# A change to a kernel

A Trainium2 kernel in raw Bass. Each change is traced through the code before it is run; then its result is given, and at the end why.

## The inputs

From the reference program:

~~~python
kernel_name = 'mk_xattn_ffn_d1_seqx_r8_7afb2b'
~~~

The reference program's inputs, by name, type and shape:

~~~text
x: float32 [4, 512, 128]
ctx_1024: float32 [4, 77, 128]
L0_xattn_Wq: float32 [128, 128]
L0_xattn_bq: float32 [128]
L0_xattn_Wk: float32 [128, 128]
L0_xattn_bk: float32 [128]
L0_xattn_Wv: float32 [128, 128]
L0_xattn_bv: float32 [128]
L0_ffn_w1: float32 [8, 512, 128]
L0_ffn_w2: float32 [8, 128, 256]
L0_ffn_router_w: float32 [8, 128]
~~~

## The kernel

This version passes the check below. Parts that the changes do not touch are left out, as marked.

~~~python
import concourse.bass as bass
from concourse import mybir
from contextlib import ExitStack
def xattn_moe_kernel(
    nc: bass.Bass,
    x_rows: bass.AP,
    x_cols: bass.AP,
    first_pack: bass.AP,
    wq_rows: bass.AP,
    later_pack: bass.AP,
    bv_row: bass.AP,
    w1_cols: bass.AP,
    w2_cols: bass.AP,
    out: bass.AP,
):
# ... lines 16 to 19 left out
    u32 = mybir.dt.uint32
    ALU = mybir.AluOpType
    ACT = mybir.ActivationFunctionType
    AX = mybir.AxisListType
    P = 128
    D = 128
    T = 512
    J = T // P
    B = x_cols.shape[1] // T
    N = B * J
# ... lines 30 to 36 stand in the diff
    EARLY = 2
    MOST = E * (P - 1)
    NT_ALL = (B * 2 * T + MOST) // P
    NT_EARLY = ((EARLY + 1) * 2 * T + MOST) // P
    NSPARE = NT_ALL - B * 2 * T // P
    AFTER = [EARLY, EARLY + 1, B]
    FULL = [-(-(n * 2 * T - MOST) // P) // 2 * 2 for n in AFTER[:-1]]
    NT = [FULL[0], FULL[1] - FULL[0], NT_ALL - FULL[1]]
    G = len(NT)
    FIRST = [sum(NT[:g]) for g in range(G)]
# ... lines 47 to 50 left out
    W = D + 1
# ... lines 52 to 58 left out
    def tiles_of(q):
        g = group_of_pair(q)
        i = q - PFIRST[g]
        return [FIRST[g] + t for t in range(2 * i, min(2 * i + 2, NT[g]))]
    def end_of(q):
        return tiles_of(q)[-1] + 1
    def pair_of(k):
        return next(q for q in range(PAIRS) if k in tiles_of(q))
    NX = 10
    NY = 4
# ... lines 69 to 76 stand in the diff
    with ctx, nc.allow_low_precision(reason="sums of whole numbers below 2**24, kept as integers"):
        def sb(name, shape, dt=fp32):
            return ctx.enter_context(nc.sbuf_tensor(name, shape, dt))
        def sem(name):
            return ctx.enter_context(nc.semaphore(name))
# ... lines 82 to 88 stand in the diff
        wrT = fpack[:, KEYS + D + 2:KEYS + D + 2 + E]
        at = (B - 1) * KEYS
        wv_rows = lpack[:, at:at + D]
        bv_col = lpack[:, at + D:at + D + 1]
        wv_ext = lpack[:, at + D + 1:at + D + 1 + XW]
        u_cols = lpack[:, LP:LP + E]
        def context(a, z):
            return fpack[:, a:z] if z <= KEYS else lpack[:, a - KEYS:z - KEYS]
        x = sb("x", [P, N, XW])
        xT = sb("xT", [D, B, T])
# ... lines 99 to 101 left out
        ident = sb("ident", [P, P])
        centre = sb("centre", [P, P])
        ones = sb("ones", [P, P])
        ones_b = sb("ones_b", [P, P], bf16)
        before_f = sb("before_f", [P, P])
        before_b = sb("before_b", [P, P], bf16)
        half_neg = sb("half_neg", [P, J])
        zeros = sb("zeros", [P, NSPARE * W])
        iota_e = sb("iota_e", [P, E])
        tile_no = sb("tile_no", [P, 1])
        tile_row = sb("tile_row", [P, 1])
        under = sb("under", [P, SEG, SEG])
        jumps = sb("jumps", [P, G, 2, SEG])
        act_warm = sb("act_warm", [P, 1])
        wq_mean = sb("wq_mean", [D, 1])
        wq_scaled = sb("wq_scaled", [D, D])
        wq_c = sb("wq_c", [D, D])
        bq_rep = sb("bq_rep", [D, P])
        bv_rep = sb("bv_rep", [D, KEYS])
        kT = sb("kT", [D, B * KEYS])
        m = sb("m", [D, B, SC])
        wr_c = m[:, 0, KEYS:SC]
        cbias = sb("cbias", [P, B * KEYS])
        vb = sb("vb", [KEYS, XW])
        v = sb("v", [KEYS, B, XV])
        st = sb("st", [P, N, 6])
        mv = sb("mv", [P, N, 2])
        veps = sb("veps", [P, N])
        rstd = sb("rstd", [P, N])
        attn = sb("attn", [P, N, KEYS])
        nmax = sb("nmax", [P, N])
# ... lines 133 to 140 stand in the diff
        inv = sb("inv", [P, N])
        near = sb("near", [P, N])
        step = sb("step", [P, 3, N])
        xn2 = sb("xn2", [P, N, 2, W])
        srt = sb("srt", [P, N, E])
        sel = sb("sel", [P, N, E], u32)
        pick = sb("pick", [P, B, 2, J + 1, E], bf16)
        row0 = sb("row0", [P, B + 1, E])
        row0_127 = sb("row0_127", [P, E])
        slot_e = sb("slot_e", [P, B, J, E])
# ... lines 151 to 175 left out
        dist = sb("dist", [P, N, E])
        dist_r = sb("dist_r", [P, N, E])
        tanh_h = sb("tanh_h", [P, N, E])
        den = sb("den", [P, N, E])
        rden = sb("rden", [P, N, E])
        prob = sb("prob", [P, N, E])
        psum_e = sb("psum_e", [P, N])
        rpsum = sb("rpsum", [P, N])
        comb = sb("comb", [P, N, 2])
# ... lines 185 to 193 left out
        part2 = sb("part2", [P, N, D])
        res = sb("res", [P, B, J, D])
        x_sorted = nc.dram_tensor("x_sorted", (ROWS, W), fp32).ap()
        y_tok = nc.dram_tensor("y_tok", (2 * N * P, D), fp32).ap()
        bank = [ctx.enter_context(nc.psum_tensor(f"bank{i}", [P, T], fp32)) for i in range(8)]
        h_ps, xT_ps, yT_ps, o_ps = bank[0:2], bank[2], bank[3], bank[4]
        k_ps, w_ps, m_ps, cb_ps = bank[0], bank[1], bank[2], bank[3]
# ... lines 201 to 205 left out
        def v_of(i):
            return v_ps[0:KEYS, 0:2 * XW] if i == 0 else w_ps[0:KEYS, P:P + 2 * XW]
# ... lines 208 to 211 left out
        s_fpack, s_wq, s_lpack, s_bv = sem("s_fpack"), sem("s_wq"), sem("s_lpack"), sem("s_bv")
        s_rows = [sem(f"s_rows{b}") for b in range(B)]
        s_cols = [sem(f"s_cols{b}") for b in range(B)]
        s_w1 = [sem(f"s_w1_{i}") for i in range(E // W_PACK)]
        s_w2 = sem("s_w2")
        s_spare, s_pads, s_zeros0 = sem("s_spare"), sem("s_pads"), sem("s_zeros0")
        s_ident0, s_ident, s_ones, s_vones, s_before0, s_before1, s_before, s_onesb, s_iota = (
            sem("s_ident0"), sem("s_ident"), sem("s_ones"), sem("s_vones"), sem("s_before0"), sem("s_before1"),
            sem("s_before"), sem("s_onesb"), sem("s_iota"))
        s_under0, s_under, s_pad, s_zeros, s_weight0, s_weight, s_homes = (
            sem("s_under0"), sem("s_under"), sem("s_pad"), sem("s_zeros"), sem("s_weight0"), sem("s_weight"),
            sem("s_homes"))
        s_wqmean, s_wqc, s_bqrep, s_bvrep, s_centre = (
            sem("s_wqmean"), sem("s_wqc"), sem("s_bqrep"), sem("s_bvrep"), sem("s_centre"))
        s_k_ps, s_k, s_wr_ps, s_wr, s_u_ps, s_u, s_bvw = (
            sem("s_k_ps"), sem("s_k"), sem("s_wr_ps"), sem("s_wr"), sem("s_u_ps"), sem("s_u"), sem("s_bvw"))
        s_m_ps, s_m, s_cb_ps, s_cb, s_v_ps, s_v = (
            sem("s_m_ps"), sem("s_m"), sem("s_cb_ps"), sem("s_cb"), sem("s_v_ps"), sem("s_v"))
        s_w1hi, s_w1lo = sem("s_w1hi"), sem("s_w1lo")
        s_half, s_st, s_mv, s_veps, s_rstd = (
            sem("s_half"), sem("s_st"), sem("s_mv"), sem("s_veps"), sem("s_rstd"))
        s_sc_ps, s_xw, s_score, s_nmax, s_exp, s_rsum = (
# ... lines 234 to 241 stand in the diff
        s_full, s_rest, s_fillr, s_rowtab, s_tab_ps, s_tab = (
            sem("s_full"), sem("s_rest"), sem("s_fillr"), sem("s_rowtab"), sem("s_tab_ps"), sem("s_tab"))
        s_scat = [sem(f"s_scat{b}") for b in range(B)]
        s_dist, s_distr, s_tanh, s_den, s_rden, s_prob, s_psum, s_rpsum, s_comb = (
            sem("s_dist"), sem("s_distr"), sem("s_tanh"), sem("s_den"), sem("s_rden"), sem("s_prob"), sem("s_psum"),
            sem("s_rpsum"), sem("s_comb"))
        s_xt = [sem(f"s_xt{i}") for i in range(NX)]
        s_xT_ps, s_xh, s_xl, s_h, s_sg, s_y = (
            sem("s_xT_ps"), sem("s_xh"), sem("s_xl"), sem("s_h"), sem("s_sg"), sem("s_y"))
        s_yT_ps, s_yT, s_o, s_ob = sem("s_yT_ps"), sem("s_yT"), sem("s_o"), sem("s_ob")
        s_back = [sem(f"s_back{i}") for i in range(NOB)]
        s_ga = [sem(f"s_ga{b}") for b in range(B - 1)]
        s_half_ga = [sem(f"s_half_ga{h}") for h in range(2)]
        s_part, s_part2, s_res, s_out = sem("s_part"), sem("s_part2"), sem("s_res"), sem("s_out")
# ... lines 256 to 260 left out
        KEY_PARTS = [(0, KEYS), (KEYS, B * KEYS)]
# ... lines 262 to 275 left out
        def _(sp):
# ... lines 277 to 312 left out
            sp.dma_start(lpack[:, 0:LP], later_pack).then_inc(s_lpack, 16)
            sp.dma_start(vb[:, 0:D], bv_row.to_broadcast([KEYS, D])).then_inc(s_bv, 16)
# ... lines 315 to 326 left out
            for g in range(G):
# ... lines 328 to 335 left out
                if g == 0:
                    fill_pads(sp, 0, SP_FILLS)
# ... lines 338 to 345 left out
        def _(pool):
# ... lines 347 to 355 left out
            nc.gpsimd.memset(v[:, :, XW:XV], 1.0).then_inc(s_vones, 1)
# ... lines 357 to 379 left out
                           allow_small_or_imprecise_dtypes=True).then_inc(s_iota, 1)
            nc.gpsimd.iota(xn2[:].bitcast(i32)[:, :, :, D].rearrange("p (b j) c -> p b j c", j=J),
                           pattern=[[2 * J * P, B], [2, J], [1, 2]], base=0, channel_multiplier=2 * J
                           ).then_inc(s_homes, 1)
            def first_norm(b):
                r = slice(b * J, (b + 1) * J)
                pool.wait_ge(s_mv, J * (b + 1))
                nc.gpsimd.tensor_scalar(veps[:, r], mv[:, r, 1], EPS, None, ALU.add).then_inc(s_veps, 1)
                pool.wait_ge(s_half, 1)
# ... lines 389 to 396 stand in the diff
                pool.wait_ge(s_homes, 1)
                pool.wait_ge(s_slots, b + 1)
                for j in range(J):
                    pool.wait_ge(s_xn, b * J + j + 1)
                    i = c * J + j
                    nc.gpsimd.indirect_dma_start(
                        out=x_sorted, out_offset=bass.IndirectOffsetOnAxis(ap=slots[:, b, i:i + 1], axis=0),
                        in_=xn2[:, b * J + j, c, :], in_offset=None,
                        bounds_check=ROWS - 1).then_inc(s_scat[b], 16)
            def send_back(q):
                pool.wait_ge(s_ob, q + 1)
                for i in range(len(tiles_of(q))):
                    nc.gpsimd.indirect_dma_start(
                        out=y_tok, out_offset=bass.IndirectOffsetOnAxis(ap=xt[:, q % NX, i, D:W].bitcast(u32), axis=0),
                        in_=ob[:, q % NOB, i, :], in_offset=None,
                        bounds_check=2 * N * P - 1, oob_is_err=False).then_inc(s_back[q % NOB], 16)
# ... lines 413 to 415 left out
            first_norm(3)
            second_norm()
            scatter(0, 0)
            scatter(0, 1)
            for b in range(1, B):
                scatter(b, 0)
                scatter(b, 1)
            for q in range(PAIRS):
                send_back(q)
        @block.scalar
        def _(act):
            act.wait_ge(s_ones, 1)
            nc.scalar.activation(act_warm[:], ones[:, 0:1], ACT.Exp)
            act.wait_ge(s_before1, 1)
            nc.scalar.activation(before_b[:], before_f[:], ACT.Copy).then_inc(s_before, 1)
            def move_k(i):
                a, z = KEY_PARTS[i]
                act.wait_ge(s_k_ps, i + 1)
                nc.scalar.activation(kT[:, a:z], k_ps[:, a:z], ACT.Identity, bias=bk).then_inc(s_k, 1)
            def move_m(i):
                a, z = KEY_PARTS[i]
                b0, b1 = a // KEYS, z // KEYS
                act.wait_ge(s_m_ps, i + 1)
                nc.scalar.activation(m[:, b0:b1, 0:KEYS], m_ps[:, a:z].rearrange("p (b k) -> p b k", k=KEYS),
                                     ACT.Copy).then_inc(s_m, 1)
            def move_cb(i):
                a, z = KEY_PARTS[i]
                act.wait_ge(s_cb_ps, i + 1)
                nc.scalar.activation(cbias[:, a:z], cb_ps[:, a:z], ACT.Copy).then_inc(s_cb, 1)
# ... lines 445 to 453 stand in the diff
                    nc.scalar.activation(attn[:, n, :], attn[:, n, :], ACT.Exp, bias=nmax[:, n:n + 1]
                                         ).then_inc(s_exp, 1)
            def move_eT(b):
                act.wait_ge(s_eT_ps, b + 1)
                nc.scalar.activation(eT[:, b, :], eT_ps[0:KEYS, :], ACT.Copy).then_inc(s_eT, 1)
            def round_w1(e):
                act.wait_ge(s_w1[e // W_PACK], 16)
                at = e * 4 * F
                nc.scalar.activation(w1[:, at:at + 2 * F], w1_raw[:, e, :], ACT.Copy).then_inc(s_w1hi, 1)
# ... lines 463 to 472 stand in the diff
                act.wait_ge(s_distr, 1)
                nc.scalar.activation(tanh_h[:], dist_r[:], ACT.Tanh, scale=0.5).then_inc(s_tanh, 1)
            def load_half(h):
                rows = y_tok[(B - 1) * 2 * J * P:, :].rearrange("(p i) d -> p i d", p=P)
                act.dma_start(ga[:, B - 1, h * J:(h + 1) * J, :], rows[:, h * J:(h + 1) * J, :]
                              ).then_inc(s_half_ga[h], 16)
            def scale_half(h):
                act.wait_ge(s_half_ga[h], 16)
                for j in range(2 * h, 2 * h + 2):
                    n = (B - 1) * J + j
                    nc.scalar.activation(part2[:, n, :], ga[:, B - 1, 2 * j + 1, :], ACT.Copy, scale=comb[:, n, 1:2]
                                         ).then_inc(s_part2, 1)
            def scale_second(b):
                act.wait_ge(s_ga[b], 16)
                act.wait_ge(s_comb, 1)
                for j in range(J):
                    n = b * J + j
                    nc.scalar.activation(part2[:, n, :], ga[:, b, 2 * j + 1, :], ACT.Copy, scale=comb[:, n, 1:2]
                                         ).then_inc(s_part2, 1)
            def round_x(q):
# ... lines 493 to 496 left out
                nc.scalar.activation(xhT[:, q % 2, 0:n, :], xT_ps[:, 0:n * P].rearrange("p (n t) -> p n t", n=n),
                                     ACT.Copy).then_inc(s_xh, 1)
            def silu(k):
                act.wait_ge(s_h, k + 1)
                if k >= NSG:
                    act.wait_ge(s_y, k - NSG + 1)
                nc.scalar.activation(sg[:, k % NSG, :], h_ps[k % 2][:, 0:F], ACT.Silu).then_inc(s_sg, 1)
            def move_yT(q):
                act.wait_ge(s_yT_ps, q + 1)
                if q >= 2:
                    act.wait_ge(s_o, q - 1)
                n = len(tiles_of(q))
                nc.scalar.activation(yT[:, q % 2, 0:n, :], yT_ps[:, 0:n * F].rearrange("p (n f) -> p n f", n=n),
                                     ACT.Copy).then_inc(s_yT, 1)
# ... lines 511 to 548 stand in the diff
                    silu(k)
                if q >= 1:
                    move_yT(q - 1)
                if q + 1 < PAIRS:
# ... lines 553 to 558 stand in the diff
                    router_tanh()
            for b in range(1, B - 1):
                scale_second(b)
            for i in range(NOB):
                act.wait_ge(s_back[i], back(PAIRS, i))
            for h in range(2):
                load_half(h)
            for h in range(2):
                scale_half(h)
        @block.vector
        def _(dve):
            nc.vector.memset(ones[:], 1.0).then_inc(s_ones, 1)
            def first_stats(b):
                dve.wait_ge(s_rows[b], 16)
                for n in range(b * J, (b + 1) * J):
                    nc.vector.bn_stats(st[:, n, :], x[:, n, 0:D]).then_inc(s_st, 1)
                for n in range(b * J, (b + 1) * J):
                    dve.wait_ge(s_st, n + 1)
                    nc.vector.bn_aggr(mv[:, n, :], st[:, n, :]).then_inc(s_mv, 1)
            def centre_wq():
# ... lines 579 to 581 left out
                nc.vector.tensor_scalar(wq_scaled[:], wq[:], 1.0 / D, None, ALU.mult, ALU.add,
                                        accum_out=wq_mean[:]).then_inc(s_wqmean, 1)
                dve.wait_ge(s_wqmean, 1)
                nc.vector.tensor_scalar(wq_c[:], wq[:], wq_mean[:], None, ALU.subtract).then_inc(s_wqc, 1)
                dve.wait_ge(s_fpack, 16)
                dve.wait_ge(s_ones, 1)
                nc.vector.tensor_scalar(bq_rep[:], ones[:], bq, None, ALU.mult).then_inc(s_bqrep, 1)
            def move_wr():
                dve.wait_ge(s_wr_ps, 1)
                nc.vector.tensor_copy(m[:, :, KEYS:SC], w_ps[:, 0:E].unsqueeze(1).to_broadcast([D, B, E])
                                      ).then_inc(s_wr, 1)
            def rep_bv():
                dve.wait_ge(s_lpack, 16)
                nc.vector.tensor_scalar(bv_rep[:], ones[:, 0:KEYS], bv_col, None, ALU.mult).then_inc(s_bvrep, 1)
# ... lines 596 to 605 stand in the diff
            def scores(b):
                dve.wait_ge(s_sc_ps, b + 1)
                dve.wait_ge(s_rstd, b + 1)
                dve.wait_ge(s_cb, 1 if b == 0 else 2)
                for j in range(J):
                    n = b * J + j
                    last = nc.vector.scalar_tensor_tensor(
                        out=attn[:, n, :], in0=sc_of(b)[:, j * SC:j * SC + KEYS], scalar=rstd[:, n:n + 1],
                        in1=cbias[:, b * KEYS:(b + 1) * KEYS], op0=ALU.mult, op1=ALU.add)
                last.then_inc(s_score, 1)
            def score_max(b):
                dve.wait_ge(s_score, b + 1)
                r = slice(b * J, (b + 1) * J)
                nc.vector.tensor_reduce(nmax[:, r], attn[:, r, :], AX.X, ALU.max, negate=True).then_inc(s_nmax, 1)
            def attend(b):
                dve.wait_ge(s_av, b + 1)
                n = b * J
                sums = av_ps[:, 0:(J - 1) * XV].rearrange("p (j v) -> p j v", v=XV)[:, :, XW:XV]
                nc.vector.reciprocal(rsum[:, n:n + J - 1].unsqueeze(2), sums).then_inc(s_rsum, 1)
# ... lines 625 to 630 stand in the diff
                        out=x2[:, n + j, :], in0=av_of(b, j)[:, 0:XW], scalar=rsum[:, n + j:n + j + 1],
                        in1=x[:, n + j, :], op0=ALU.mult, op1=ALU.add).then_inc(s_x2, 1)
# ... lines 633 to 642 stand in the diff
                chosen = sel[:, b * J:(b + 1) * J, 0:2].rearrange("p j c -> p c j")
                nc.vector.tensor_tensor(pick[:, b, :, 0:J, :],
# ... lines 645 to 661 stand in the diff
                r = slice(b * J, (b + 1) * J)
                done = 3 * (b - 1)
                dve.wait_ge(s_near, b)
                nc.vector.tensor_tensor(step[:, 0, r], near[:, r], near[:, r], ALU.mult).then_inc(s_step, 1)
                dve.wait_ge(s_step, done + 1)
                nc.vector.tensor_tensor(step[:, 1, r], step[:, 0, r], veps2[:, r], ALU.mult).then_inc(s_step, 1)
                dve.wait_ge(s_step, done + 2)
                nc.vector.tensor_scalar(step[:, 2, r], step[:, 1, r], -0.5, 1.5, ALU.mult, ALU.add).then_inc(s_step, 1)
                dve.wait_ge(s_step, done + 3)
                nc.vector.tensor_tensor(rstd2[:, r], step[:, 2, r], near[:, r], ALU.mult).then_inc(s_rstd2, 1)
# ... lines 672 to 678 stand in the diff
                dve.wait_ge(s_iota, 1)
                if b >= 1:
                    dve.wait_ge(s_row0, b)
                nc.vector.tensor_tensor(slot_e[:, b, :, :], pos_of(b)[:, 0:J, :],
                                        row0[:, b, :].unsqueeze(1).to_broadcast([P, J, E]), ALU.add).then_inc(s_slote, 1)
                nc.vector.tensor_tensor(row0[:, b + 1, :], pos_of(b)[:, J, :], row0[:, b, :], ALU.add
                                        ).then_inc(s_row0, 1)
                dve.wait_ge(s_slote, b + 1)
                nc.vector.tensor_tensor(slot_p[:, b, :, :, :], pick[:, b, :, 0:J, :],
                                        slot_e[:, b, :, :].unsqueeze(1).to_broadcast([P, 2, J, E]),
                                        ALU.mult).then_inc(s_slotp, 1)
                dve.wait_ge(s_slotp, b + 1)
                nc.vector.tensor_reduce(slots[:, b, :].rearrange("p (c j) -> p c j", c=2), slot_p[:, b, :, :, :],
                                        AX.X, ALU.add).then_inc(s_slots, 1)
            def tile_rows(g, n_of, r_of, m):
                done = 9 * g
                dve.wait_ge(s_under, 1)
                nc.vector.tensor_tensor(ahead_p[:, g, 0:m, 0:m], n_of.unsqueeze(1).to_broadcast([P, m, m]),
                                        under[:, 0:m, 0:m], ALU.mult).then_inc(s_rowtab, 1)
                dve.wait_ge(s_rowtab, done + 1)
                nc.vector.tensor_reduce(ahead[:, g, 0:m], ahead_p[:, g, 0:m, 0:m], AX.X, ALU.add).then_inc(s_rowtab, 1)
                dve.wait_ge(s_rowtab, done + 2)
                nc.vector.tensor_tensor(end[:, g, 0:m], ahead[:, g, 0:m], n_of, ALU.add).then_inc(s_rowtab, 1)
                nc.vector.scalar_tensor_tensor(out=off[:, g, 0:m], in0=ahead[:, g, 0:m], scalar=-float(P), in1=r_of,
                                               op0=ALU.mult, op1=ALU.add).then_inc(s_rowtab, 1)
                dve.wait_ge(s_rowtab, done + 4)
                nc.vector.tensor_scalar(off[:, g, m:m + 1], end[:, g, m - 1:m], -float(P), float(SPARE_ROW), ALU.mult,
                                        ALU.add).then_inc(s_rowtab, 1)
# ... lines 707 to 711 left out
                nc.vector.scalar_tensor_tensor(out=behind[:, g, :, 0:m],
                                               in0=end[:, g, 0:m].unsqueeze(1).to_broadcast([P, 2, m]),
                                               scalar=tile_no[:], in1=jumps[:, g, :, 0:m], op0=ALU.is_le,
                                               op1=ALU.mult).then_inc(s_rowtab, 1)
                dve.wait_ge(s_rowtab, done + 7)
                nc.vector.tensor_reduce(sums[:, g, :], behind[:, g, :, 0:m], AX.X, ALU.add).then_inc(s_rowtab, 1)
                dve.wait_ge(s_rowtab, done + 8)
                nc.vector.scalar_tensor_tensor(out=row_col[:, g:g + 1], in0=sums[:, g, 0:1], scalar=off[:, g, 0:1],
                                               in1=tile_row[:], op0=ALU.add, op1=ALU.add).then_inc(s_rowtab, 1)
# ... lines 721 to 725 left out
            def full_tiles(g):
                done = 4 * g
                dve.wait_ge(s_row0, AFTER[g])
                nc.vector.tensor_tensor(cnt_i[:, g, :], row0[:, AFTER[g], :], row0[:, 0, :], ALU.subtract
                                        ).then_inc(s_full, 1)
                dve.wait_ge(s_full, done + 1)
                nc.vector.tensor_scalar(full[:, g, :], cnt_i[:, g, :], 7, None, ALU.logical_shift_right
                                        ).then_inc(s_full, 1)
                dve.wait_ge(s_full, done + 2)
                n_of, r_of = full[:, 0, :], row0[:, 0, :]
                if g >= 1:
                    nc.vector.tensor_tensor(n_full[:], full[:, g, :], taken[:, g - 1, :], ALU.subtract
                                            ).then_inc(s_full, 1)
                    nc.vector.scalar_tensor_tensor(out=r_full[:], in0=taken[:, g - 1, :], scalar=float(P),
                                                   in1=row0[:, 0, :], op0=ALU.mult, op1=ALU.add).then_inc(s_full, 1)
                    done = done + 2
                    dve.wait_ge(s_full, done + 2)
                    n_of, r_of = n_full[:], r_full[:]
                tile_rows(g, n_of, r_of, E)
                nc.vector.tensor_scalar(left[:, g, :], ahead[:, g, 0:E], -1.0, float(NT[g]), ALU.mult, ALU.add
                                        ).then_inc(s_full, 1)
                dve.wait_ge(s_full, done + 3)
                if g == 0:
                    nc.vector.scalar_tensor_tensor(out=taken[:, 0, :], in0=left[:, 0, :], scalar=0.0, in1=n_of,
                                                   op0=ALU.max, op1=ALU.min).then_inc(s_full, 1)
                    done = done - 1
                else:
                    nc.vector.tensor_scalar(cnt_up[:], cnt_i[:, g, :], float(P - 1), None, ALU.add).then_inc(s_full, 1)
                    nc.vector.scalar_tensor_tensor(out=new[:, g, :], in0=left[:, g, :], scalar=0.0, in1=n_of,
                                                   op0=ALU.max, op1=ALU.min).then_inc(s_full, 1)
                    dve.wait_ge(s_full, done + 5)
                    nc.vector.tensor_tensor(taken[:, g, :], new[:, g, :], taken[:, g - 1, :], ALU.add
                                            ).then_inc(s_full, 1)
                    done = done + 1
                dve.wait_ge(s_full, done + 5)
# ... lines 761 to 763 left out
            def rest_sizes():
# ... lines 765 to 773 left out
                nc.vector.scalar_tensor_tensor(out=r_seg[:, 0:E], in0=taken[:, G - 2, :], scalar=float(P),
                                               in1=row0[:, 0, :], op0=ALU.mult, op1=ALU.add).then_inc(s_rest, 1)
                nc.vector.scalar_tensor_tensor(out=r_seg[:, E:SEG], in0=low[:], scalar=float(P), in1=row0[:, 0, :],
                                               op0=ALU.mult, op1=ALU.add).then_inc(s_rest, 1)
# ... lines 778 to 780 left out
            def split_w1(e):
                dve.wait_ge(s_w1[e // W_PACK], 16)
                dve.wait_ge(s_w1hi, e + 1)
                at = e * 4 * F
                nc.vector.tensor_tensor(w1[:, at + 2 * F:at + 4 * F], w1_raw[:, e, :],
                                        w1[:, at:at + 2 * F].bitcast(fp32), ALU.subtract).then_inc(s_w1lo, 1)
            def weigh_a():
                dve.wait_ge(s_srt, N)
                dve.wait_ge(s_rstd2, B)
                nc.vector.tensor_tensor(dist[:], srt[:], srt[:, :, 0:1].to_broadcast([P, N, E]), ALU.subtract
                                        ).then_inc(s_dist, 1)
                dve.wait_ge(s_dist, 1)
                nc.vector.tensor_tensor(dist_r[:], dist[:], bcast(rstd2[:], E), ALU.mult).then_inc(s_distr, 1)
            def weigh_b():
                dve.wait_ge(s_tanh, 1)
                nc.vector.tensor_scalar(den[:], tanh_h[:], -1.0, 1.0, ALU.mult, ALU.add).then_inc(s_den, 1)
# ... lines 797 to 799 left out
                nc.vector.scalar_tensor_tensor(out=prob[:], in0=tanh_h[:], scalar=1.0, in1=rden[:], op0=ALU.add,
                                               op1=ALU.mult).then_inc(s_prob, 1)
                dve.wait_ge(s_prob, 1)
                nc.vector.tensor_reduce(psum_e[:], prob[:], AX.X, ALU.add).then_inc(s_psum, 1)
# ... lines 804 to 806 left out
                nc.vector.tensor_tensor(comb[:], prob[:, :, 0:2], bcast(rpsum[:], 2), ALU.mult).then_inc(s_comb, 1)
            def add_first(b):
                dve.wait_ge(s_ga[b], 16)
                dve.wait_ge(s_comb, 1)
                for j in range(J):
                    n = b * J + j
                    nc.vector.scalar_tensor_tensor(out=part1[:, n, :], in0=ga[:, b, 2 * j, :], scalar=comb[:, n, 0:1],
                                                   in1=x2[:, n, 0:D], op0=ALU.mult, op1=ALU.add).then_inc(s_part, 1)
            def combine(b):
                add_first(b)
                for j in range(J):
                    n = b * J + j
                    dve.wait_ge(s_part, n + 1)
                    nc.vector.scalar_tensor_tensor(out=res[:, b, j, :], in0=ga[:, b, 2 * j + 1, :],
                                                   scalar=comb[:, n, 1:2], in1=part1[:, n, :], op0=ALU.mult,
                                                   op1=ALU.add).then_inc(s_res, 1)
            def combine_scaled(b):
# ... lines 824 to 826 left out
                nc.vector.tensor_tensor(res[:, b, :, :], part1[:, b * J:(b + 1) * J, :], part2[:, b * J:(b + 1) * J, :],
                                        ALU.add).then_inc(s_res, J)
            def combine_half(h):
                dve.wait_ge(s_half_ga[h], 16)
                n = (B - 1) * J + 2 * h
                for j in range(2 * h, 2 * h + 2):
                    i = (B - 1) * J + j
                    nc.vector.scalar_tensor_tensor(out=part1[:, i, :], in0=ga[:, B - 1, 2 * j, :],
                                                   scalar=comb[:, i, 0:1], in1=x2[:, i, 0:D], op0=ALU.mult, op1=ALU.add
# ... lines 836 to 838 left out
                nc.vector.tensor_tensor(res[:, B - 1, 2 * h:2 * h + 2, :], part1[:, n:n + 2, :], part2[:, n:n + 2, :],
                                        ALU.add).then_inc(s_res, 2)
# ... lines 841 to 847 left out
            def multiply(k):
# ... lines 849 to 851 left out
                nc.vector.tensor_tensor(y[:, k % NY, :], h_ps[k % 2][:, F:2 * F], sg[:, k % NSG, :],
                                        ALU.mult).then_inc(s_y, 1)
# ... lines 854 to 860 left out
            centre_wq()
            move_wr()
            first_stats(0)
            rep_bv()
            scores(0)
            score_max(0)
            move_u()
            first_stats(1)
            move_v(0)
# ... lines 870 to 880 stand in the diff
            score_max(2)
# ... lines 882 to 920 stand in the diff
                    multiply(k)
                if q + 1 < PAIRS:
                    split_x(q + 1)
                for k in tiles[1:]:
                    multiply(k)
# ... lines 926 to 935 stand in the diff
                if q == TANH_AT - 1:
                    weigh_a()
                if q == TANH_AT + 1:
                    weigh_b()
            combine(0)
            for b in range(1, B - 1):
                combine_scaled(b)
            for h in range(2):
                combine_half(h)
        @block.tensor
        def _(pe):
# ... lines 947 to 962 left out
                nc.tensor.matmul(cb_ps[:, a:z], bq_rep[:], kT[:, a:z], start=True, stop=True).then_inc(s_cb_ps, 1)
            def centre_router():
                pe.wait_ge(s_centre, 1)
                nc.tensor.matmul(w_ps[:, 0:E], centre[:], wrT, start=True, stop=True).then_inc(s_wr_ps, 1)
            def route_values():
                pe.wait_ge(s_wr, 1)
                nc.tensor.matmul(w_ps[:, E:2 * E], wv_rows, wr_c, start=True, stop=True).then_inc(s_u_ps, 1)
                pe.wait_ge(s_bvrep, 1)
                nc.tensor.matmul(w_ps[0:KEYS, 2 * E:3 * E], bv_rep[:], wr_c, start=True, stop=True).then_inc(s_u_ps, 1)
# ... lines 972 to 977 stand in the diff
                last.then_inc(s_v_ps, 1)
            def score(b):
                pe.wait_ge(s_cols[b], 16)
                pe.wait_ge(s_m, 1 if b == 0 else 2)
                pe.wait_ge(s_wr, 1)
                if b == 2:
                    pe.wait_ge(s_k, 2)
                if b == 3:
                    pe.wait_ge(s_slote, 1)
                    pe.wait_ge(s_row0, 1)
                    pe.wait_ge(s_x2, J)
# ... lines 989 to 992 left out
            def transpose_attn(b):
                if b >= 1:
                    pe.wait_ge(s_eT, b)
                for j in range(J):
                    pe.wait_ge(s_exp, b * J + j + 1)
                    last = nc.tensor.transpose(eT_ps[0:KEYS, j * P:(j + 1) * P], attn[:, b * J + j, :], ident[:])
                last.then_inc(s_eT_ps, 1)
            def weigh_values(b):
# ... lines 1001 to 1004 left out
                if b >= 1:
                    pe.wait_ge(s_x2, J * b)
# ... lines 1007 to 1082 left out
            pe.wait_ge(s_lpack, 16)
# ... lines 1084 to 1118 left out
            pe.wait_ge(s_x2, B * J)
            pe.wait_ge(s_w1lo, E)
            pe.wait_ge(s_w2, 16)
            for q in range(-1, PAIRS + 1):
                tiles = tiles_of(q) if 0 <= q < PAIRS else []
                for k in tiles[:1]:
                    expand(q, k, experts[k])
                if q >= 1:
                    transpose_y(q - 1)
                if q + 1 < PAIRS:
                    transpose_rows(q + 1)
                for k in tiles[1:]:
                    expand(q, k, experts[k])
                if 0 <= q < PAIRS - 1:
# ... lines 1133 to 1139 stand in the diff
def kernel(**inputs):
    import numpy as np
    import concourse.bacc as bacc
    from concourse.bass_utils import run_bass_kernel_spmd
    x = np.asarray(inputs["x"])
    context = np.asarray(inputs["ctx_1024"])
    B, T, D = x.shape
    w1 = np.asarray(inputs["L0_ffn_w1"])
    w2 = np.asarray(inputs["L0_ffn_w2"])
    E = w1.shape[0]
    P = 128
# ... lines 1151 to 1175 left out
~~~

## The check

Each version is built for the chip and then run in the instruction-level simulator with its race detector on. The run must end, and the outputs must be finite and agree with the reference within bounds. A version can fail by a data race, a semaphore race, a deadlock, NaN or inf, wrong values, a read of memory that it has not written, or a refusal by the build. The simulator fills memory that was never written with NaN and refuses most reads of bytes that still belong to an earlier tile.

## Change 1, to the kernel above

~~~diff
--- before.py
+++ after.py
@@ -30,7 +30,8 @@
     E = w1_cols.shape[1] // (4 * P)
     F = w2_cols.shape[1] // (E * D) * P
     KEYS = first_pack.shape[1] - D - 2 - E
-    XW = D + E
+    XE = D + E
+    XW = XE + 1
     XV = XW + 1
     SC = KEYS + E
     EPS = 1e-5
@@ -69,8 +70,8 @@
     NSG = 3
     NOB = 10
     W_PACK = 2
-    SP_FILLS = 2
-    TABLES_AT = 2
+    SP_FILLS = 4
+    TABLES_AT = 3
     TANH_AT = PFIRST[2] + 2
     EARLY_PAIRS = pair_of(NT_EARLY - 1) + 1
     ctx = ExitStack()
@@ -82,7 +83,7 @@
         fpack = sb("fpack", [D, KEYS + D + 2 + E])
         wq = sb("wq", [D, D])
         LP = (B - 1) * KEYS + D + 1 + D
-        lpack = sb("lpack", [D, LP + E])
+        lpack = sb("lpack", [D, LP + E + 1])
         wkT = fpack[:, KEYS:KEYS + D]
         bk = fpack[:, KEYS + D:KEYS + D + 1]
         bq = fpack[:, KEYS + D + 1:KEYS + D + 2]
@@ -133,8 +134,8 @@
         rsum = sb("rsum", [P, N])
         eT = sb("eT", [KEYS, B, T])
         x2 = sb("x2", [P, N, XW])
-        st2 = sb("st2", [P, N, 6])
-        mv2 = sb("mv2", [P, N, 2])
+        square = sb("square", [P, D])
+        ssq = sb("ssq", [P, N])
         veps2 = sb("veps2", [P, N])
         rstd2 = sb("rstd2", [P, N])
         nbias2 = sb("nbias2", [P, N])
@@ -234,8 +235,8 @@
             sem("s_sc_ps"), sem("s_xw"), sem("s_score"), sem("s_nmax"), sem("s_exp"), sem("s_rsum"))
         s_eT_ps, s_eT, s_av, s_x2 = sem("s_eT_ps"), sem("s_eT"), sem("s_av"), sem("s_x2")
         s_inv, s_near, s_step = sem("s_inv"), sem("s_near"), sem("s_step")
-        s_st2, s_mv2, s_veps2, s_rstd2, s_nb2, s_xn = (
-            sem("s_st2"), sem("s_mv2"), sem("s_veps2"), sem("s_rstd2"), sem("s_nb2"), sem("s_xn"))
+        s_ssq, s_sums, s_xsum, s_veps2, s_rstd2, s_nb2, s_xn = (
+            sem("s_ssq"), sem("s_sums"), sem("s_xsum"), sem("s_veps2"), sem("s_rstd2"), sem("s_nb2"), sem("s_xn"))
         s_srt, s_sel, s_pick, s_pos, s_slote, s_row0, s_slotp, s_slots = (
             sem("s_srt"), sem("s_sel"), sem("s_pick"), sem("s_pos"), sem("s_slote"), sem("s_row0"), sem("s_slotp"),
             sem("s_slots"))
@@ -389,8 +390,9 @@
                 pool.wait_ge(s_veps, b + 1)
                 nc.gpsimd.tensor_tensor(rstd[:, r], veps[:, r], half_neg[:], ALU.pow).then_inc(s_rstd, 1)
             def second_norm():
-                pool.wait_ge(s_mv2, J)
-                nc.gpsimd.tensor_scalar(veps2[:, 0:J], mv2[:, 0:J, 1], EPS, None, ALU.add).then_inc(s_veps2, 1)
+                pool.wait_ge(s_ssq, J)
+                nc.gpsimd.tensor_scalar(veps2[:, 0:J], ssq[:, 0:J], float(D) ** -3, EPS, ALU.mult, ALU.add
+                                        ).then_inc(s_veps2, 1)
                 pool.wait_ge(s_veps2, 1)
                 nc.gpsimd.tensor_tensor(rstd2[:, 0:J], veps2[:, 0:J], half_neg[:], ALU.pow).then_inc(s_rstd2, 1)
             def scatter(b, c):
@@ -445,9 +447,25 @@
             def move_xw(b):
                 act.wait_ge(s_score, b + 1)
                 act.wait_ge(s_rows[b], 16)
-                nc.scalar.activation(x[:, b * J:(b + 1) * J, D:XW],
+                nc.scalar.activation(x[:, b * J:(b + 1) * J, D:XE],
                                      sc_of(b)[:, 0:J * SC].rearrange("p (j s) -> p j s", s=SC)[:, :, KEYS:SC],
                                      ACT.Copy).then_inc(s_xw, 1)
+            def sum_values():
+                act.wait_ge(s_lpack, 16)
+                nc.scalar.activation(square[:], wv_ext[:, 0:D], ACT.Copy, scale=-1.0, accum_out=wv_ext[:, XE:XW]
+                                     ).then_inc(s_sums, 1)
+                act.wait_ge(s_bv, 16)
+                nc.scalar.activation(square[0:KEYS, :], vb[:, 0:D], ACT.Copy, scale=-1.0, accum_out=vb[:, XE:XW]
+                                     ).then_inc(s_sums, 1)
+            def sum_x(b):
+                act.wait_ge(s_mv, J * (b + 1))
+                nc.scalar.activation(x[:, b * J:(b + 1) * J, XE], mv[:, b * J:(b + 1) * J, 0], ACT.Copy, scale=-float(D)
+                                     ).then_inc(s_xsum, 1)
+            def squares(b):
+                for n in range(b * J, (b + 1) * J):
+                    act.wait_ge(s_x2, n + 1)
+                    nc.scalar.activation(square[:], x2[:, n, 0:D], ACT.Square, scale=float(D), bias=x2[:, n, XE:XW],
+                                         accum_out=ssq[:, n:n + 1]).then_inc(s_ssq, 1)
             def softmax_exp(b):
                 act.wait_ge(s_nmax, b + 1)
                 for n in range(b * J, (b + 1) * J):
@@ -463,10 +481,10 @@
             def root(b):
                 act.wait_ge(s_inv, b)
                 nc.scalar.activation(near[:, b * J:(b + 1) * J], inv[:, b * J:(b + 1) * J], ACT.Sqrt).then_inc(s_near, 1)
-            def normalise(b):
+            def normalise(b, blocks=range(J)):
                 act.wait_ge(s_nb2, b + 1)
                 act.wait_ge(s_rstd2, b + 1)
-                for n in range(b * J, (b + 1) * J):
+                for n in [b * J + j for j in blocks]:
                     nc.scalar.activation(xn2[:, n, :, 0:D], x2[:, n, 0:D].unsqueeze(1).to_broadcast([P, 2, D]), ACT.Identity,
                                          scale=rstd2[:, n:n + 1], bias=nbias2[:, n:n + 1]).then_inc(s_xn, 1)
             def router_tanh():
@@ -511,38 +529,49 @@
             move_k(0)
             move_m(0)
             move_cb(0)
+            sum_values()
             move_k(1)
             move_xw(0)
             softmax_exp(0)
+            sum_x(0)
             move_eT(0)
             move_m(1)
+            sum_x(1)
+            squares(0)
             move_cb(1)
             round_w1(0)
-            round_w1(1)
             normalise(0)
             move_xw(1)
             softmax_exp(1)
-            round_w1(2)
+            round_w1(1)
             move_eT(1)
-            round_w1(3)
+            sum_x(2)
             move_xw(2)
             softmax_exp(2)
-            round_w1(4)
+            sum_x(3)
+            squares(1)
             move_eT(2)
-            round_w1(5)
-            round_w1(6)
+            nc.scalar.activation(act_warm[:], ones[:, 0:1], ACT.Sqrt)
+            round_w1(2)
             root(1)
             nc.scalar.activation(act_warm[:], ones[:, 0:1], ACT.Exp)
             normalise(1)
-            round_w1(7)
+            squares(2)
+            round_w1(3)
             move_xw(3)
             softmax_exp(3)
+            nc.scalar.activation(act_warm[:], ones[:, 0:1], ACT.Sqrt)
             root(2)
             move_eT(3)
+            round_w1(4)
             normalise(2)
+            round_w1(5)
+            round_w1(6)
+            round_w1(7)
+            squares(3)
             root(3)
-            normalise(3)
             nc.scalar.activation(act_warm[:], ones[:, 0:1], ACT.Silu)
+            normalise(3, range(0, J // 2))
             for q in range(-1, PAIRS + 1):
                 tiles = tiles_of(q) if 0 <= q < PAIRS else []
                 for k in tiles[:1]:
@@ -553,6 +582,8 @@
                     round_x(q + 1)
                 for k in tiles[1:]:
                     silu(k)
+                if q == 0:
+                    normalise(3, range(J // 2, J))
                 if 0 <= q < E - SP_FILLS:
                     fill_pads(act, SP_FILLS + q, 1)
                 if q == TANH_AT:
@@ -596,10 +627,11 @@
             def move_u():
                 dve.wait_ge(s_u_ps, 2)
                 nc.vector.tensor_copy(u_cols, w_ps[:, E:2 * E]).then_inc(s_u, 1)
-                nc.vector.tensor_copy(vb[:, D:XW], w_ps[0:KEYS, 2 * E:3 * E]).then_inc(s_bvw, 1)
+                nc.vector.tensor_copy(vb[:, D:XE], w_ps[0:KEYS, 2 * E:3 * E]).then_inc(s_bvw, 1)
             def move_v(i):
                 dve.wait_ge(s_v_ps, i + 1)
                 dve.wait_ge(s_bv, 16)
+                dve.wait_ge(s_sums, 2)
                 dve.wait_ge(s_bvw, 1)
                 nc.vector.tensor_tensor(v[:, 2 * i:2 * i + 2, 0:XW], v_of(i).rearrange("k (b d) -> k b d", d=XW),
                                         vb[:].unsqueeze(1).to_broadcast([KEYS, 2, XW]), ALU.add).then_inc(s_v, 1)
@@ -625,6 +657,7 @@
                 nc.vector.reciprocal(rsum[:, n + J - 1:n + J], av_of(b, J - 1)[:, XW:XV]).then_inc(s_rsum, 1)
                 dve.wait_ge(s_rsum, 2 * (b + 1))
                 dve.wait_ge(s_xw, b + 1)
+                dve.wait_ge(s_xsum, b + 1)
                 dve.wait_ge(s_rows[b], 16)
                 for j in range(J):
                     nc.vector.scalar_tensor_tensor(
@@ -633,10 +666,10 @@
             def select(b):
                 for n in range(b * J, (b + 1) * J):
                     dve.wait_ge(s_x2, n + 1)
-                    nc.vector.max(srt[:, n, :], x2[:, n, D:XW]).then_inc(s_srt, 1)
+                    nc.vector.max(srt[:, n, :], x2[:, n, D:XE]).then_inc(s_srt, 1)
                 for n in range(b * J, (b + 1) * J):
                     dve.wait_ge(s_srt, n + 1)
-                    nc.vector.max_index(sel[:, n, :], srt[:, n, :], x2[:, n, D:XW]).then_inc(s_sel, 1)
+                    nc.vector.max_index(sel[:, n, :], srt[:, n, :], x2[:, n, D:XE]).then_inc(s_sel, 1)
                 dve.wait_ge(s_sel, J * (b + 1))
                 dve.wait_ge(s_iota, 1)
                 dve.wait_ge(s_pad, 1)
@@ -645,17 +678,11 @@
                                         iota_e[:].unsqueeze(1).unsqueeze(1).to_broadcast([P, 2, J, E]),
                                         chosen.unsqueeze(3).to_broadcast([P, 2, J, E]),
                                         ALU.is_equal).then_inc(s_pick, 1)
-            def second_stats(b):
-                for n in range(b * J, (b + 1) * J):
-                    dve.wait_ge(s_x2, n + 1)
-                    nc.vector.bn_stats(st2[:, n, :], x2[:, n, 0:D]).then_inc(s_st2, 1)
-                for n in range(b * J, (b + 1) * J):
-                    dve.wait_ge(s_st2, n + 1)
-                    nc.vector.bn_aggr(mv2[:, n, :], st2[:, n, :]).then_inc(s_mv2, 1)
             def invert(b):
                 r = slice(b * J, (b + 1) * J)
-                dve.wait_ge(s_mv2, J * (b + 1))
-                nc.vector.tensor_scalar(veps2[:, r], mv2[:, r, 1], EPS, None, ALU.add).then_inc(s_veps2, 1)
+                dve.wait_ge(s_ssq, J * (b + 1))
+                nc.vector.tensor_scalar(veps2[:, r], ssq[:, r], float(D) ** -3, EPS, ALU.mult, ALU.add
+                                        ).then_inc(s_veps2, 1)
                 dve.wait_ge(s_veps2, b + 1)
                 nc.vector.reciprocal(inv[:, r], veps2[:, r]).then_inc(s_inv, 1)
             def refine(b):
@@ -672,7 +699,7 @@
             def norm_bias(b):
                 r = slice(b * J, (b + 1) * J)
                 dve.wait_ge(s_rstd2, b + 1)
-                nc.vector.scalar_tensor_tensor(out=nbias2[:, r], in0=mv2[:, r, 0], scalar=-1.0, in1=rstd2[:, r],
+                nc.vector.scalar_tensor_tensor(out=nbias2[:, r], in0=x2[:, r, XE], scalar=1.0 / D, in1=rstd2[:, r],
                                                op0=ALU.mult, op1=ALU.mult).then_inc(s_nb2, 1)
             def place(b):
                 dve.wait_ge(s_pos, b + 1)
@@ -870,11 +897,10 @@
             first_stats(2)
             first_stats(3)
             attend(0)
-            second_stats(0)
             select(0)
+            scores(1)
             norm_bias(0)
             place(0)
-            scores(1)
             score_max(1)
             move_v(1)
             scores(2)
@@ -882,39 +908,35 @@
             split_w1(0)
             split_w1(1)
             attend(1)
-            second_stats(1)
+            select(1)
             invert(1)
-            select(1)
-            split_w1(2)
             place(1)
             refine(1)
             norm_bias(1)
             attend(2)
-            second_stats(2)
-            invert(2)
             select(2)
             scores(3)
             score_max(3)
+            invert(2)
             place(2)
             full_tiles(0)
             refine(2)
             norm_bias(2)
+            split_w1(2)
             split_w1(3)
             move_tables(0)
             split_w1(4)
+            attend(3)
+            select(3)
             split_w1(5)
-            attend(3)
-            second_stats(3)
             invert(3)
-            select(3)
             split_w1(6)
+            split_w1(7)
             place(3)
             fill_rows()
             refine(3)
             norm_bias(3)
-            split_w1(7)
             split_x(0)
-            full_tiles(1)
             for q in range(PAIRS + 1):
                 tiles = tiles_of(q) if q < PAIRS else []
                 for k in tiles[:1]:
@@ -926,10 +948,12 @@
                 if q >= 1:
                     move_o(q - 1)
                 if q == 0:
+                    full_tiles(1)
+                if q == 1:
                     move_tables(1)
-                if q == 1:
+                if q == 2:
                     rest_sizes()
-                if q == 2:
+                if q == 3:
                     rest_rows()
                 if q == TABLES_AT + 1:
                     move_tables(G - 1)
@@ -972,6 +996,7 @@
             def project_values(i):
                 pe.wait_ge(s_u, 1)
                 pe.wait_ge(s_bvw, 1)
+                pe.wait_ge(s_sums, 1)
                 for b in (2 * i, 2 * i + 1):
                     last = nc.tensor.matmul(v_of(i)[:, b % 2 * XW:(b % 2 + 1) * XW],
                                             context(b * KEYS, (b + 1) * KEYS), wv_ext, start=True, stop=True)
@@ -1133,7 +1158,7 @@
                     load_experts(q + 1)
                 if q >= 1:
                     contract(q - 1, experts)
-                if q == 0:
+                if q == 1:
                     transpose_tables(1)
                 if q == TABLES_AT + 1:
                     transpose_tables(G - 1)
~~~

### Trace

1. The hunks in order.
- Widths: `XE = D + E`, `XW = XE + 1`, so XW goes 136 to 137 and XV to 138 (D 128, E 8).
- `SP_FILLS` 2 to 4, `TABLES_AT` 2 to 3.
- `lpack` gains a column.
- `st2`/`mv2` give way to `square`, `ssq`. `s_st2`/`s_mv2` give way to `s_ssq`, `s_sums`, `s_xsum`.
- Pool `second_norm` reads `ssq`.
- ACT: `move_xw` stops at XE; `sum_values`, `sum_x`, `squares` are new; `normalise` takes blocks; the order changes.
- DVE: `move_u`, `move_v`, `attend`, `select`, `invert`, `norm_bias` are edited, `second_stats` goes, the order changes.
- PE: `project_values` waits `s_sums` 1; `transpose_tables(1)` moves to q 1.

2. Algebra. Is the extra column the negated row sum? `x[..., XE]` is mean times -128, so -sum(x). `wv_ext[:, XE:XW]` and `vb[:, XE:XW]` are row sums scaled by -1. Hence attention column XE is -sum of the value output, and `attend` gives `x2[..., XE]` = -sum(x2). `squares` sums (128·x2 - sum)², which is 128³ times the variance. `float(D) ** -3` undoes that. `norm_bias` gives x2[XE]/128·rstd = -mean·rstd. The values hold.

3. Who writes each new byte? `wv_ext` starts at at+D+1 and LP = at+2D+1, so its columns are D weights, E columns `u_cols`, then column LP+E, inside the width LP+E+1. That last column comes from the first `sum_values` activation, and `project_values` waits `s_sums` 1. `vb[:, XE:XW]` comes from the second, and `move_v` waits 2. `vb[:, D:XE]` stays with DVE under `s_bvw`, so the writes are disjoint. The ones memset uses XW:XV, now column 137, and `sums` and `rsum` use the same names.

4. `x[:, :, XE]`: `sum_x(b)` waits `s_mv` 4(b+1), increments `s_xsum`, and `attend(b)` waits b+1. The sums are issued 0, 1, 2, 3 on ACT alone, so no other increment can meet the wait. `squares` waits `s_x2` n+1 before reading its bias column; `ssq` readers wait `s_ssq` 4, 8, 12, 16.

5. `square` is rewritten by consecutive ACT instructions with no wait. Is that a race? Nobody reads it, both writers are ACT, and the Trainium skill calls ScalarE's queue strict FIFO. `act_warm` is handled likewise. Bias and scale operands are legal fp32, Square is table-driven, and an accumulator output is an ACTIVATE feature.

6. PSUM widths. `v_of(0)` takes 274 columns; `v_of(1)` ends at 128+274 = 402, below 512. `sums` spans 3·138 = 414. The place of `av_of(b, J-1)` is in left-out lines. The SBUF growth is only small items: `square` adds 512 bytes a partition, and `st2` and `mv2`, which go, held 512 together.

7. Mixed `s_veps2`: Pool increments once, DVE later. Could DVE's increment meet Pool's wait for 1? `norm_bias(0)` waits `s_rstd2` 1, which follows Pool's pow, and precedes `invert(1)` on DVE. The order is kept. The same chain orders `s_rstd2`.

8. First-sequence deadlock question. DVE `norm_bias(0)` needs Pool, which needs ACT `squares(0)`. ACT before it needs `s_score` 1, `s_nmax` 1, `s_mv` 8 and `s_m_ps` 2; `first_stats(1)` is before `attend(0)`. DVE `scores(1)` waits `s_cb` 2, and `move_cb(1)` follows `squares(0)`, whose `s_x2` 4 comes from the earlier `attend(0)`. This runs.

9. `scores(1)` now precedes `place(0)`. Does PE or ACT lose an order? `score_max(1)` still follows `place(0)`, so exp(1) and `transpose_attn(1)` stay behind it. Only `move_xw(1)` is freed, reading `sc_of(1)`. `score(3)` waits `s_slote` 1, which places `pos_of(0)` with `sc_of(3)`; no line puts it with `sc_of(1)`.

10. Middle sequences. `split_w1(1)` needs `round_w1(1)`, behind `softmax_exp(1)`, fed by `score_max(1)` before it. `invert(1)` needs `squares(1)`, behind `softmax_exp(2)` and `sum_x(3)`, both fed already. `select(1)` precedes `invert(1)`, so PE has its pick. `refine(1)` needs `root(1)`, which needs `s_inv` 1. `invert(2)` needs `squares(2)`, behind `normalise(1)`, fed by `norm_bias(1)`. `refine(2)` needs `root(2)` behind `softmax_exp(3)`, fed by `score_max(3)`.

11. Last sequence. `split_w1(4)` precedes `attend(3)` and needs `round_w1(4)`, behind `move_eT(3)`, which needs only exp(3) and PE. `split_w1(5)` needs `normalise(2)`, fed by `norm_bias(2)`. `invert(3)` needs `squares(3)`, behind round 5 to 7 and after `attend(3)`. `root(3)` follows `s_inv` 3. Closed.

12. `normalise(3)` splits into j 0,1 before the loop and j 2,3 at q 0. `s_xn` reaches 14, then 16 in ACT order, matching b·J+j+1. Does ACT at q 0 need rows of sequence 3? FULL[0] is ceil(1032/128)=9, rounded to 8 tiles, four pairs; FULL[1] is 16. Pairs 0 and 1 belong to group 0, with AFTER 2. No cycle on the printed lines.

13. Tables. DVE now does `full_tiles(1)` at q 0, `move_tables(1)` at 1, `rest_sizes` 2, `rest_rows` 3, `move_tables(2)` at 4. PE transposes at 1 and 4. Group 1 begins at pair 4, prepared at q 3; group 2 begins at pair 8, prepared at q 7. `s_rowtab` counts 9g keep order. The table bank and its waits are left out; at q 1 `contract(0)` now precedes the transpose, as `contract(2)` did for group 2 at q 3.

14. Fills: SP takes experts 0..3, ACT takes 4+q for q 0..3, so 4..7. Eight in all, each once.

15. Removed waits: `s_st2`/`s_mv2` served only the removed buffers. `select` waits `s_x2` itself.

16. Weighing: no certain fault appears. The riskiest new access is the accumulator column of `wv_ext`, closed by `pe.wait_ge(s_sums, 1)`; the residual risk is the unseen PSUM placement for tables and `av_of`. A pass is forecast.

Verdict before the run: it passes the check (chance of passing: 77 in 100).

### Result

The version failed with a data race.

~~~text
RaceCondition: Single-core race (core 0)
WRITE(square) without proper synchronization with prior op WRITE(square) which is Activation instruction #6, but this WRITE is only synchronized with Activation instructions through #3.
Prior Instruction I-1094 : ACT Activation wait:S[s_lpack]>=16 out=[dt.float32@square_set:[[128, 128], [1, 128]], dt.float32@lpack_set+496:[[497, 128], [1, 1]]] in=[dt.float32@lpack_set+360:[[497, 128], [1, 128]], 0, -1, 0] func=ActivationFunctionType.Copy  update:S[s_sums]++1
Current Instruction I-1096 : ACT Activation wait:S[s_bv]>=16 out=[dt.float32@square_set:[[128, 77], [1, 128]], dt.float32@vb_set+136:[[137, 77], [1, 1]]] in=[dt.float32@vb_set:[[137, 77], [1, 128]], 0, -1, 0] func=ActivationFunctionType.Copy  update:S[s_sums]++1
~~~

## Why change 1 failed

Another version passed the same check. Against the failing version:

~~~diff
--- before.py
+++ after.py
@@ -113,7 +113,7 @@
         tile_row = sb("tile_row", [P, 1])
         under = sb("under", [P, SEG, SEG])
         jumps = sb("jumps", [P, G, 2, SEG])
-        act_warm = sb("act_warm", [P, 1])
+        act_warm = sb("act_warm", [P, 5])
         wq_mean = sb("wq_mean", [D, 1])
         wq_scaled = sb("wq_scaled", [D, D])
         wq_c = sb("wq_c", [D, D])
@@ -134,7 +134,6 @@
         rsum = sb("rsum", [P, N])
         eT = sb("eT", [KEYS, B, T])
         x2 = sb("x2", [P, N, XW])
-        square = sb("square", [P, D])
         ssq = sb("ssq", [P, N])
         veps2 = sb("veps2", [P, N])
         rstd2 = sb("rstd2", [P, N])
@@ -427,7 +426,7 @@
         @block.scalar
         def _(act):
             act.wait_ge(s_ones, 1)
-            nc.scalar.activation(act_warm[:], ones[:, 0:1], ACT.Exp)
+            nc.scalar.activation(act_warm[:, 0:1], ones[:, 0:1], ACT.Exp)
             act.wait_ge(s_before1, 1)
             nc.scalar.activation(before_b[:], before_f[:], ACT.Copy).then_inc(s_before, 1)
             def move_k(i):
@@ -452,10 +451,10 @@
                                      ACT.Copy).then_inc(s_xw, 1)
             def sum_values():
                 act.wait_ge(s_lpack, 16)
-                nc.scalar.activation(square[:], wv_ext[:, 0:D], ACT.Copy, scale=-1.0, accum_out=wv_ext[:, XE:XW]
+                nc.scalar.activation(xn2[:, 0, 0, 0:D], wv_ext[:, 0:D], ACT.Copy, scale=-1.0, accum_out=wv_ext[:, XE:XW]
                                      ).then_inc(s_sums, 1)
                 act.wait_ge(s_bv, 16)
-                nc.scalar.activation(square[0:KEYS, :], vb[:, 0:D], ACT.Copy, scale=-1.0, accum_out=vb[:, XE:XW]
+                nc.scalar.activation(xn2[0:KEYS, 1, 0, 0:D], vb[:, 0:D], ACT.Copy, scale=-1.0, accum_out=vb[:, XE:XW]
                                      ).then_inc(s_sums, 1)
             def sum_x(b):
                 act.wait_ge(s_mv, J * (b + 1))
@@ -464,7 +463,7 @@
             def squares(b):
                 for n in range(b * J, (b + 1) * J):
                     act.wait_ge(s_x2, n + 1)
-                    nc.scalar.activation(square[:], x2[:, n, 0:D], ACT.Square, scale=float(D), bias=x2[:, n, XE:XW],
+                    nc.scalar.activation(xn2[:, n, 0, 0:D], x2[:, n, 0:D], ACT.Square, scale=float(D), bias=x2[:, n, XE:XW],
                                          accum_out=ssq[:, n:n + 1]).then_inc(s_ssq, 1)
             def softmax_exp(b):
                 act.wait_ge(s_nmax, b + 1)
@@ -551,16 +550,16 @@
             sum_x(3)
             squares(1)
             move_eT(2)
-            nc.scalar.activation(act_warm[:], ones[:, 0:1], ACT.Sqrt)
+            nc.scalar.activation(act_warm[:, 1:2], ones[:, 0:1], ACT.Sqrt)
             round_w1(2)
             root(1)
-            nc.scalar.activation(act_warm[:], ones[:, 0:1], ACT.Exp)
+            nc.scalar.activation(act_warm[:, 2:3], ones[:, 0:1], ACT.Exp)
             normalise(1)
             squares(2)
             round_w1(3)
             move_xw(3)
             softmax_exp(3)
-            nc.scalar.activation(act_warm[:], ones[:, 0:1], ACT.Sqrt)
+            nc.scalar.activation(act_warm[:, 3:4], ones[:, 0:1], ACT.Sqrt)
             root(2)
             move_eT(3)
             round_w1(4)
@@ -570,7 +569,7 @@
             round_w1(7)
             squares(3)
             root(3)
-            nc.scalar.activation(act_warm[:], ones[:, 0:1], ACT.Silu)
+            nc.scalar.activation(act_warm[:, 4:5], ones[:, 0:1], ACT.Silu)
             normalise(3, range(0, J // 2))
             for q in range(-1, PAIRS + 1):
                 tiles = tiles_of(q) if 0 <= q < PAIRS else []
~~~

`square` is one buffer written by every accumulating ACTIVATE the change adds. In `sum_values` the first writes `square[:]` after `act.wait_ge(s_lpack, 16)`, and the second writes `square[0:KEYS, :]` after `act.wait_ge(s_bv, 16)`. Neither wait covers the first instruction's completion, which is signalled only by `s_sums`, and ACT never waits on it. The message says so: the prior write is Activation instruction #6, while the current one is synchronized only through #3. The rule comes from the message: two writes by ACT to the same bytes need a semaphore chain or an explicit drain between them, even if no one reads them.

The repair deletes `square` and sends the dumps to blocks of `xn2`: blocks 0 and 1 in `sum_values`, block n in `squares`. For blocks 0 and 1 the later `squares(0)` write follows `act.wait_ge(s_x2, n + 1)`, which lies behind `dve.wait_ge(s_sums, 2)` in `move_v`. `normalise` writes block n after waits that depend on `s_ssq`. This orders the writes rather than hiding them. The five warm-up writes to `act_warm`, two of them added by the change, also get separate columns.

No value was at stake, since nothing reads `square`; the skill's strict FIFO for ScalarE orders issue, and its stale-read measurements concern reads. For a dead output the objection appears to be the checker's alone; not run on a chip.

The trace in hindsight. Step 5 went wrong. It named the exact pair, "`square` is rewritten by consecutive ACT instructions with no wait", then closed it with the strict FIFO queue and the absence of a reader. That assumed that issue order orders writes for the race check. The Trainium skill's vector-engine page warns that a same-engine read-after-write is not safe without a semaphore, including a read of a ScalarE accumulator output; it does not speak of two writes. The printed code also waits between dependent instructions of one engine, as in `dve.wait_ge(s_wqmean, 1)`. Asking which wait in `sum_values` covers the first write to `square` would have shown the fault, since none does. The same step took `act_warm` as a precedent without asking which waits stand between its writes; the repair also separates those writes, and the message does not say whether they would have been refused.

Step 12 correctly called 8 tiles four pairs, and "group 2 begins at pair 8" in step 13 rests on the same arithmetic and stands. Step 16 then called the accumulator column the riskiest access, although that one has a real wait; the discarded main output beside it had none.

To carry over. To be used off TensorE: when a change adds instructions with a throwaway output, check every pair of writes to that scratch buffer for a semaphore chain or an explicit drain, even on one in-order engine and even if nothing reads it, because this race detector counts such writes.
